# A change to a kernel

A Trainium2 kernel in raw Bass. Each change is traced through the code before it is run; then its result is given, and at the end why.

## The inputs

From the reference program:

~~~python
kernel_name = 'mk_conv_attn_hybrid_d2_conv_nhwc512_r2_d53e91'
~~~

The reference program's inputs, by name, type and shape:

~~~text
x: float32 [4, 32, 32, 256]
L0_conv_W_theta: float32 [256, 32]
L0_conv_b_theta: float32 [32]
L0_conv_W_phi: float32 [256, 32]
L0_conv_b_phi: float32 [32]
L0_conv_W_g: float32 [256, 32]
L0_conv_b_g: float32 [32]
L0_conv_W_out: float32 [32, 256]
L0_conv_b_out: float32 [256]
L1_attn_w_qkv: float32 [768, 256]
L1_attn_w_out: float32 [256, 256]
L1_attn_b_out: float32 [256]
L1_ffn_W_gate: float32 [256, 16]
L1_ffn_W1: float32 [16, 256, 512]
L1_ffn_W2: float32 [16, 512, 256]
~~~

## The kernel

This version passes the check below. Parts that the changes do not touch are left out, as marked.

~~~python
from contextlib import ExitStack
import concourse.bass as bass
from concourse import mybir
P = 128
ALU = mybir.AluOpType
ACT = mybir.ActivationFunctionType
AX = mybir.AxisListType
F32 = mybir.dt.float32
BF16 = mybir.dt.bfloat16
F32R = mybir.dt.float32r
I32 = mybir.dt.int32
U32 = mybir.dt.uint32
# ... lines 13 to 17 left out
class Chain:
    def __init__(self, sem, per_pass=0):
        self.sem, self.per_pass, self.n = sem, per_pass, 0
    def link(self, eng, ins, i=None):
        self.n += 1
        ins.then_inc(self.sem, 1)
        eng.wait_ge(self.sem, self.n if i is None else i * self.per_pass + self.n)
# ... lines 25 to 29 left out
):
    B, HH, WW, D = x.shape
    N = HH * WW
    T = B * N
    NT = N // P
    TT = T // P
    KC = D // P
    F = w_theta.shape[1]
    HD = D // HEADS
    M = P
    RUN = N // M
    GH = P // HD
    NG = HEADS // GH
    E, _, H = w1.shape
    HC = H // P
    BLOCKS = 2 * T // P + E - 1
    COLS = BLOCKS + 1
# ... lines 47 to 50 left out
    PLACE = [HEAD_AT.index(h) for h in range(HEADS)]
# ... lines 52 to 58 left out
    with ExitStack() as ctx:
        def sb(name, shape, dt=F32):
            return ctx.enter_context(nc.sbuf_tensor(name, shape, dt))
        def sem(name):
            return ctx.enter_context(nc.semaphore(name))
        PS = ctx.enter_context(nc.psum_tensor("PS", [P, 8, 512], F32))
        ident = sb("ident", [P, P])
        stacked_ident = sb("stacked_ident", [P, HD])
        ones = sb("ones", [P, P])
        lower = sb("lower", [P, P])
        low = sb("low", [P, 5696])
        wT_qkv = low[:, 0:1536].rearrange("p (c n) -> p c n", c=KC)
        wT_out1 = low[:, 1536:2048].rearrange("p (c n) -> p c n", c=KC)
        w_tpg = low[:, 2048:2240].rearrange("p (c n) -> p c n", c=KC)
        xm = low[:, 2304:2560].rearrange("p (c m) -> p c m", c=KC)
        wo0_sb = low[:, 2560:2816]
        bias_col = sb("bias_col", [P, 1])
        bo0 = low[:, 2816:3072]
        bo1 = low[:, 3072:3328]
        wgate_sb = sb("wgate_sb", [P, KC, HD])
# ... lines 79 to 85 stand in the diff
        x1 = arena[:, 4096:6144].rearrange("p (t d) -> p t d", d=D)
        xn = arena[:, 6144:8192].rearrange("p (t d) -> p t d", d=D)
        xT = arena[:, 8192:10240].rearrange("p (c n) -> p c n", c=KC)
        theta_parts = sb("theta_parts", [P, N], F32R)
        phi_parts = sb("phi_parts", [P, N], F32R)
        uppers = arena[:, 10240:11264]
        tpgT = arena[:, 12288:13312]
        Pm = arena[:, 13312:15360].rearrange("p (b n) -> p b n", b=2)
        PT = arena[:, 15360:17408].rearrange("p (b n) -> p b n", b=2)
# ... lines 95 to 99 left out
        RX = arena[:, 23552:25600].rearrange("p (g h r m) -> p g h r m", g=NG, h=GH, r=2)
        AT = arena[:, 26624:27648].rearrange("p (g n) -> p g n", g=NG)
        kl_bd = arena[:, 27648:28672].rearrange("p (g n) -> p g n", g=NG)
        misc = low[:, 3328:4352].rearrange("p (a n) -> p a n", a=4)
# ... lines 104 to 106 left out
        q_lm = low[:, 4608:4864].rearrange("p (g m) -> p g m", g=NG)
        OT = low[:, 4864:5376].rearrange("p (b n) -> p b n", b=2)
# ... lines 109 to 113 left out
        row_inv = sb("row_inv", [P, NT])
        small = sb("small", [P, 64])
        stats = sb("stats", [P, 8])
        minus_half = sb("minus_half", [P, 1])
        aggr = sb("aggr", [P, NT, 4])
        BW = COLS
        iota_i = sb("iota_i", [P, 256], I32)
        iota_e = sb("iota_e", [P, E])
        iota_blk = sb("iota_blk", [P, BW])
# ... lines 123 to 135 stand in the diff
        pos_i = sb("pos_i", [P, 3, TT * 2], I32)
        pos_lo = sb("pos_lo", [P, TT * 2], BF16)
# ... lines 138 to 150 stand in the diff
        hot_val = low[:, 4224:5504].bitcast(BF16).rearrange("p (b a j n) -> p b a j n", b=2, a=2, j=2 * ST)
        slot = sb("slot", [P, 4, BW])
        slot_i = sb("slot_i", [P, BW], I32)
        pick_i = sb("pick_i", [P, BW], I32)
        token_of = sb("token_of", [P, BW], I32)
        row_of = sb("row_of", [P, BW], I32)
        expert_of = sb("expert_of", [P, BW], I32)
        block_no = sb("block_no", [P, BW])
        first_of = sb("first_of", [P, 2, BW])
        release = sb("release", [P, BW, 4], I32)
        w1_sb = arena[:, 0:E * KC * H]
        w2_sb = arena[:, E * KC * H:E * (KC * H + HC * D)]
        xg = low[:, 0:4 * (D + 2)].rearrange("p (b d) -> p b d", b=4)
        xgT = low[:, 1040:1552].rearrange("p (b c n) -> p b c n", b=2, c=KC)
        w1_now = low[:, 1552:3600].rearrange("p (b n) -> p b n", b=2)
        hT = low[:, 3600:4624].rearrange("p (b c n) -> p b c n", b=2, c=HC)
        y_sb = low[:, 4624:5648].rearrange("p (b d) -> p b d", b=4)
# ... lines 168 to 180 left out
        dve_chain0 = Chain(sem("dve_chain0"))
# ... lines 182 to 219 left out
        gate_mm = sem("gate_mm")
        gate_ready = sem("gate_ready")
        xn_ready = sem("xn_ready")
        x2_done = sem("x2_done")
        xn_free = sem("xn_free")
        dev_ready = sem("dev_ready")
        dev2_ready = sem("dev2_ready")
        xn2_ready = sem("xn2_ready")
        xn2_stored = sem("xn2_stored")
# ... lines 229 to 239 stand in the diff
        tables_ready = sem("tables_ready")
        release_ready = sem("release_ready")
        scatter_ok = sem("scatter_ok")
        expert_dma = [sem(f"expert_dma{k}") for k in range(2)]
        experts_loaded = sem("experts_loaded")
        xg_loaded = [sem(f"xg_loaded{u}") for u in range(4)]
        y_stored = [sem(f"y_stored{u}") for u in range(4)]
        xt_mm = sem("xt_mm")
        xgT_ready = sem("xgT_ready")
# ... lines 249 to 255 left out
        gates_made = sem("gates_made")
        gates_stored = sem("gates_stored")
        out_stored = sem("out_stored")
        block = ctx.enter_context(nc.Block())
        def ahead(i, u, k):
            return not isinstance(i, int) or 4 * i + u + k < BLOCKS
        pieces = [(p, g, None) for p in ("scores", "transpose", "norm 1", "norm inf", "start") for g in range(NG)]
        pieces += [(k, g, pair) for k in range(PINV_ITERS - 1) for g in range(NG) for pair in range(2)]
        pieces += [(PINV_ITERS - 1, g, None) for g in range(NG)]
        n_pieces = len(pieces)
        assert n_pieces == 4 * NT
# ... lines 267 to 272 stand in the diff
        UNIT_BANK.update({-4: 4, -3: 5, -2: 6, -1: 7})
        UNIT_PREV = {6: 0, 7: 1, 10: 2, 11: 3, 12: 4, 13: 5, 14: 8, 15: 9, 20: 16, 21: 17, 22: 20, 23: 21}
        mm_count = lambda i, n: i * BULK + (FIRST + n + 1)
        dve_count = lambda i, n: i * (BULK // 2) + (FIRST // 2 + n // 2 + 1)
        act_count = lambda i, n: i * (BULK // 2) + (FIRST // 2 + (n + 1) // 2)
        UNITS = 3 * NT
        RAW = 13312
        def s_banks(u):
            return 4 if NT <= u < 2 * NT else (4, 6)[u % 2]
        passed = {e: sem(f"passed_{e}") for e in ("pool", "pe", "dve", "sp", "act")}
        def apart(eng, name):
            eng.sem_inc(passed[name], 1)
        @block.gpsimd
        def _(pool):
            link = lambda ins: pool_chain.link(pool, ins)
            link(pool.memset(ident[:], 0.0))
            link(pool.affine_select(out=ident[:], in_=ident[:], compare_op=ALU.not_equal, fill=1.0, base=0,
                                    pattern=[[-1, P]], channel_multiplier=1))
            link(pool.memset(stacked_ident[:], 0.0))
            for j in range(QUADS):
                link(pool.affine_select(out=stacked_ident[:], in_=stacked_ident[:], compare_op=ALU.not_equal,
                                        fill=1.0, base=-HD * j, pattern=[[-1, HD]], channel_multiplier=1))
            link(pool.memset(lower[:], 1.0))
            link(pool.affine_select(out=lower[:], in_=lower[:], compare_op=ALU.is_gt, fill=0.0, base=0,
                                    pattern=[[1, P]], channel_multiplier=-1))
            pool.memset(ones[:], 1.0).then_inc(consts_ready, 1)
            link(pool.memset(minus_half[:], -0.5))
            link(pool.iota(iota_i[:, 0:255], pattern=[[1, 255]], base=0, channel_multiplier=0))
            pool.iota(iota_i[:, 255:256], pattern=[[1, 1]], base=0, channel_multiplier=1).then_inc(consts_ready, 1)
# ... lines 302 to 304 left out
            def deviation(t, i):
                pool_steps.link(pool, pool.tensor_scalar(aggr[:, t, 2:3], aggr[:, t, 1:2], EPS_LN, None, ALU.add), i)
                return pool.tensor_tensor(aggr[:, t, 3:4], aggr[:, t, 2:3], minus_half[:], ALU.pow)
            def add_bias(j):
                pool.wait_ge(x_loaded, (j + 1) * 16)
                pool.tensor_tensor(xb, xs, bo0.unsqueeze(1).broadcast_to([P, NT, D]), ALU.add).then_inc(xb_ready, 1)
# ... lines 311 to 317 left out
            with pool.Fori(0, B) as i:
                for t in range(NT + 1):
                    if t < NT:
                        pool.wait_ge(x1_done, i * NT + t + 1)
                        apart(pool, "pool")
                        deviation(t, i).then_inc(dev_ready, 1)
                    if t >= 1:
                        pool.wait_ge(xn_ready, i * NT + t)
                        pool.tensor_tensor(x1[:, t - 1, :], x1[:, t - 1, :], bo1, ALU.add).then_inc(x1b_ready, 1)
                add_bias(i + 1)
                for t in range(NT):
                    pool.wait_ge(x2_done, i * NT + t + 1)
                    apart(pool, "pool")
# ... lines 331 to 333 left out
                of_sample = lambda rows: rows.rearrange("(b t p) d -> b p t d", p=P, t=NT)[i]
                pool.dma_start(of_sample(rows_dram)[:, :, 0:D], xn).then_inc(xn2_stored, 16)
                pool.dma_start(of_sample(out_rows), t2[:]).then_inc(out_stored, 16)
# ... lines 337 to 339 left out
            def gather(n):
                pool.indirect_dma_start(xg[:, n % 4, :], None, rows_dram,
                                        bass.IndirectOffsetOnAxis(ap=token_of[:, n:n + 1], axis=0)).then_inc(xg_loaded[n % 4], 16)
            def add_rows(n):
                if n + 4 < BLOCKS:
                    pool.wait_ge(xt_mm, n + 1)
                    pool.wait_ge(parts_made, n + 1)
                    gather(n + 4)
                pool.wait_ge(y_copied, n + 3)
                pool.wait_ge(scatter_ok, n + 1)
# ... lines 350 to 368 stand in the diff
                gather(n)
            pool.wait_ge(tables_ready, 1)
            for n in range(BLOCKS):
                add_rows(n)
        @block.sync
        def _(sp):
            load_x = lambda j: sp.dma_start(xs, x_dram.rearrange("p (b t) d -> b p t d", t=NT)[j]).then_inc(x_loaded, 16)
            load_x(0)
            c = lambda ap: ap.rearrange("(f o) -> f o", o=1)
# ... lines 378 to 390 left out
            sp.dma_start(wgate_sb[:, :, 0:E], w_gate.rearrange("(c p) e -> p c e", p=P)).then_inc(weights_loaded, 16)
            with sp.Fori(0, B - 1) as i:
# ... lines 393 to 395 left out
                apart(sp, "sp")
                load_x(i + 1)
            sp.wait_ge(x_loaded, B * 16)
            sp.sem_inc(x_loaded, 16)
            sp.wait_ge(sample_done, B)
            sp.wait_ge(xn2_stored, 16 * B)
# ... lines 402 to 404 left out
            for e in range(E):
                if e == 4:
                    sp.wait_ge(gates_made, 1)
                    sp.dma_start(rows_dram.rearrange("(t p) d -> p t d", p=P)[:, :, D:D + 2], gates[:]).then_inc(gates_stored, 16)
                loaded = expert_dma[e % len(expert_dma)]
                sp.dma_start(w1_sb.rearrange("p (e c h) -> p e c h", e=E, c=KC)[:, e],
                             w1.rearrange("e (c p) h -> p e c h", p=P)[:, e]).then_inc(loaded, 16)
                sp.dma_start(w2_sb.rearrange("p (e c d) -> p e c d", e=E, c=HC)[:, e],
# ... lines 413 to 415 left out
            for e in range(E - len(expert_dma) + 1, E):
# ... lines 417 to 422 left out
            with sp.Fori(4, BLOCKS) as n:
                landed = [sp.value_load(release[0:1, bass.ds(n, 1), u:u + 1].rearrange("p o u -> p (o u)"), min_val=16,
# ... lines 425 to 435 left out
        def _(pe):
            pe.wait_ge(consts_ready, 1)
            i = 0
            def bulk_free(n):
                if n in UNIT_PREV:
                    last = UNIT_PREV[n]
                    pe.wait_ge(bulk_act if last % 2 else bulk_dve, (act_count if last % 2 else dve_count)(i, last))
# ... lines 443 to 457 left out
            def turn_g(j):
                pe.wait_ge(tpg_ready, j * 2 + 2)
                apart(pe, "pe")
# ... lines 461 to 466 left out
            def scores(u, k):
# ... lines 468 to 470 left out
                elif k == 0 and NT < u <= 2 * NT:
                    pe.wait_ge(s_exp, i * UNITS + u)
                elif k == 0 and u >= 2:
# ... lines 474 to 477 left out
                elif u < 2 * NT:
# ... lines 479 to 482 left out
                else:
                    t = u - 2 * NT
                    for a in range(2):
                        rows = slice(R2 * a, R2 * a + R2)
# ... lines 487 to 510 left out
            with pe.Fori(0, B) as i:
# ... lines 512 to 523 left out
                def turn_inverses(t):
# ... lines 525 to 529 left out
                    for g in range(NG):
                        for j in range(QUADS):
                            h = g * GH + j
                            mm = pe.matmul(PS[HD * j:HD * j + HD, 0, g * P:(g + 1) * P], head_inv[:, t % 2, PLACE[h]:PLACE[h] + 1].broadcast_to([P, HD]),
# ... lines 534 to 557 left out
                def finish(u):
# ... lines 559 to 563 left out
                    elif u < 2 * NT:
# ... lines 565 to 622 left out
                for k in range(NG):
                    for a in range(2):
                        rows = slice(R2 * a, R2 * a + R2)
# ... lines 626 to 635 left out
                def inverse_piece(p, g, pair):
# ... lines 637 to 641 left out
                    elif p == "norm 1":
                        mm = pe.matmul(bank, ones[:], RX[:, g, :, 1, :], start=True, stop=True)
                    elif p == "norm inf":
                        mm = pe.matmul(bank, ones[:], AT[:, g, :], start=True, stop=True)
                    elif p == "start":
# ... lines 647 to 649 left out
                    elif p < PINV_ITERS - 1:
# ... lines 651 to 658 left out
                for s in range(NT + 1):
                    mine = slot_pieces.get(s, [])
# ... lines 661 to 670 left out
                    for piece in mine[0:2]:
# ... lines 672 to 674 left out
                    for piece in mine[2:]:
# ... lines 676 to 720 left out
                    mm.then_inc(gate_mm, 1)
                pe.wait_ge(xn2_ready, (i + 1) * NT)
                turn(22, xn, 1)
                turn_g(i + 1)
                bulk_done(23)
                gate()
                parts_ready(i + 1)
                for k in range(2):
                    scores(0, k)
# ... lines 730 to 751 stand in the diff
                pe.wait_ge(xg_loaded[b], 16 * (r + 1))
                transposes(pe, p, [xg[:, b, c * P:(c + 1) * P] for c in range(KC)]).then_inc(xt_mm, 1)
            def hidden(n, p, again):
                pe.wait_ge(xgT_ready, n + 1)
                pe.wait_ge(w1_staged, n + 1)
                if again:
                    pe.wait_ge(gelu_done, n - 1)
                for hc in range(HC):
                    for c in range(KC):
# ... lines 761 to 763 left out
            def rows_out(n, p, e):
                pe.wait_ge(gelu_done, n + 1)
                pe.wait_ge(y_copied, n + 1)
                for c in range(HC):
                    mm = pe.matmul(PS[:, 6 + p, 0:D], hT[:, p, c, :], w2_sb[:, bass.ds(e * (HC * D) + c * D, D)],
                                   start=c == 0, stop=c == HC - 1)
                mm.then_inc(y_mm, 1)
            def expert_block(i, u, again=True):
                p = u % 2
                n = i * 4 + u
                if ahead(i, u, 1):
                    hidden(n + 1, 1 - p, again or u >= 1)
# ... lines 776 to 783 left out
            with pe.Fori(1, ROUNDS) as i:
# ... lines 785 to 789 left out
        def _(act):
# ... lines 791 to 793 left out
            def bulk(n, dst, scale=1.0):
                act.wait_ge(bulk_mm, mm_count(i, n))
                act.activation(dst, PS[:, UNIT_BANK[n], :], ACT.Identity, scale=scale).then_inc(bulk_act, 1)
# ... lines 797 to 800 left out
            def parts(j, half):
                cols = slice(half * 512, half * 512 + 512)
# ... lines 803 to 813 left out
            with act.Fori(0, B) as i:
                def exponentials(u):
# ... lines 816 to 824 left out
                    else:
                        for h in range(HEADS):
                            o = h * M
                            ins = act.activation(Pm[:, u % 2, o:o + M], src[:, o:o + M], ACT.Exp, bias=neg_max[:, u % 2, h:h + 1],
                                                 accum_out=head_sum[:, u % 2, h:h + 1])
                        ins.then_inc(s_exp, 1)
# ... lines 831 to 844 left out
                bulk(3, qT[:, 1, 0:512], scale=HD ** -0.5)
                bulk(5, kT[:, 1, 0:512])
                bulk(7, xT[:, 1, 512:1024])
                bulk(9, qT[:, 1, 512:1024], scale=HD ** -0.5)
# ... lines 849 to 862 left out
                    if s == NT - 1:
                        bulk(17, x0T[:, 1, 0:512])
                bulk(19, xT[:, 1, 0:512])
                bulk(21, x0T[:, 1, 512:1024])
                for half in range(2):
                    tpg_out(i + 1, half)
                parts(i + 1, 0)
                bulk(23, xT[:, 1, 512:1024])
                parts(i + 1, 1)
# ... lines 872 to 889 stand in the diff
                act.wait_ge(experts_loaded, e + 1)
                if again:
                    act.wait_ge(h_mm, n - 1)
                apart(act, "act")
                act.copy(w1_now[:, p, :], w1_sb[:, bass.ds(e * (KC * H), KC * H)]).then_inc(w1_staged, 1)
            def gelu(i, u, again=True):
                p = u % 2
                n = i * 4 + u
                act.wait_ge(h_mm, n + 1)
                if again or u >= 2:
                    act.wait_ge(y_mm, n - 1)
                apart(act, "act")
                act.activation(hT[:, p].rearrange("p c n -> p (c n)"), PS[:, 2 + p, :], ACT.Gelu).then_inc(gelu_done, 1)
# ... lines 903 to 908 left out
            with act.Fori(1, ROUNDS) as i:
# ... lines 910 to 912 left out
                gelu(ROUNDS, u)
        @block.vector
        def _(dve):
            dve.memset(wgate_sb[:], 0.0).then_inc(wgate_cleared, 1)
            dve_chain0.link(dve, dve.memset(arena[:, 27648:28672], 0.0))
            dve.memset(small[:, 0:1], 0.0).then_inc(padded, 1)
            dve.wait_ge(consts_ready, 2)
            dve.tensor_copy(iota_e[:], iota_i[:, 0:E])
            dve.tensor_scalar(iota_blk[:], iota_i[:, 0:BW], float(P), None, ALU.mult)
# ... lines 922 to 932 stand in the diff
                dve.wait_ge(bulk_mm, mm_count(i, n))
                src = PS[:, UNIT_BANK[n], :]
                if scale is not None:
                    cp = dve.tensor_scalar(dst, src, scale, None, ALU.mult)
                else:
                    cp = dve.tensor_copy(dst, src)
                cp.then_inc(bulk_dve, 1)
            def maxima(u, pass_no=None):
                dve.wait_ge(s_mm, (i if pass_no is None else pass_no) * UNITS + u + 1)
# ... lines 942 to 947 left out
                dve.tensor_reduce(dst, src, AX.X, ALU.max, negate=True).then_inc(s_max, 1)
            def parts(j, half):
                cols = slice(half * 512, half * 512 + 512)
# ... lines 951 to 954 left out
                for dst, quarters, rows in ((theta_parts, (2, 3), slice(0, F)), (phi_parts, (1, 3), slice(F, 2 * F))):
                    for q in quarters:
                        ins = dve.tensor_tensor(dst[F * q:F * q + F, cols], tpgT[rows, cols], uppers[rows, cols], ALU.subtract)
                ins.then_inc(parts_dve, 1)
# ... lines 959 to 962 left out
            bulk(-2, x0T[:, 0, 512:1024])
            for half in range(2):
                parts(0, half)
            maxima(0)
            for n in range(4):
                dve.wait_ge(prep_mm, n + 1)
                for r in (2 * n, 2 * n + 1):
                    src = PS[:, n, (r % 2) * D:(r % 2 + 1) * D].rearrange("p (c m) -> p c m", c=KC)
                    dst = wT_qkv[:, :, r * P:(r + 1) * P] if r < 6 else wT_out1[:, :, (r - 6) * P:(r - 5) * P]
# ... lines 972 to 977 stand in the diff
                    u = 2 * NT + t
                    dve.wait_ge(s_exp, i * UNITS + u + 1)
                    if t >= 2:
                        dve.wait_ge(inv_mm, i * NT + t - 1)
                    dve.reciprocal(head_inv[:, t % 2, :], head_sum[:, u % 2, :]).then_inc(inv_ready, 1)
                def turned(t):
                    u = 2 * NT + t
                    dve.wait_ge(t_mm, i * UNITS + u + 1)
                    dve.wait_ge(pv_mm, i * UNITS + u - 1)
                    dve.tensor_copy(PT[:, u % 2, 512:1024], PS[:, 3, :]).then_inc(t_dve, 1)
                def out_t(u):
# ... lines 989 to 993 left out
                    else:
                        dve.wait_ge(inv_copied, i * NT + u - 2 * NT + 1)
                        dve.tensor_tensor(OT[:, u % 2, :], PS[:, 0, 256:512], inv_T[:, u % 2, :], ALU.mult).then_inc(ot_ready, 1)
                def moments(row, t, done):
                    link(dve.bn_stats(stats[:, 0:6], row))
                    apart(dve, "dve")
                    dve.bn_aggr(aggr[:, t, 0:2], stats[:, 0:6]).then_inc(done, 1)
                def norm(row, t):
                    return dve.tensor_scalar(xn[:, t, :], row, aggr[:, t, 0:1], aggr[:, t, 3:4], ALU.subtract, ALU.mult)
# ... lines 1003 to 1010 left out
                def rows0(t):
                    u = t
                    link(dve.reciprocal(row_inv[:, t:t + 1], row_sum[:, t:t + 1]))
                    dve.wait_ge(pr_mm, i * UNITS + u + 1)
                    dve.scalar_tensor_tensor(x1[:, t, :], PS[:, 1, 0:D], row_inv[:, t:t + 1], xb[:, t, :],
                                             ALU.mult, ALU.add).then_inc(pr_used, 1)
                    dve.wait_ge(pr_used, i * UNITS + u + 1)
                    moments(x1[:, t, :], t, x1_done)
                def rows1(t):
# ... lines 1020 to 1022 left out
                    dve.tensor_tensor(t2_row(t), PS[:, 1, 0:D], x1[:, t, :], ALU.add).then_inc(pr_used, 1)
                    dve.wait_ge(pr_used, i * UNITS + u + 1)
                    apart(dve, "dve")
# ... lines 1026 to 1028 left out
                for s in range(NT + 2):
# ... lines 1030 to 1041 left out
                    if s == NT:
                        bulk(2, qT[:, 0, 0:512], scale=HD ** -0.5)
# ... lines 1044 to 1048 left out
                for c in range(KC):
                    ins = dve.tensor_reduce(xm[:, c, :], xT[:, c, :].rearrange("p (m r) -> p m r", r=RUN), AX.X, ALU.add)
                ins.then_inc(xm_ready, 1)
                bulk(8, qT[:, 0, 512:1024], scale=HD ** -0.5)
                bulk(10, kT[:, 0, 512:1024])
                dve.wait_ge(lm_mm, i + 1)
                for j in range(GH):
                    rows = slice(HD * j, HD * j + HD)
                    sums = PS[rows, 6, :].rearrange("p (a g m) -> p a g m", a=2, g=NG)
                    dve.tensor_scalar(kl_bd[rows, :, j * M:(j + 1) * M], sums[:, 1], 1.0 / RUN, None, ALU.mult)
                for a in range(2):
                    dve.tensor_scalar(q_lm_turned[R2 * (1 - a):R2 * (2 - a)].rearrange("p g m -> p (g m)"),
                                      PS[R2 * a:R2 * (a + 1), 6, 0:NG * M], HD ** -0.5 / RUN, None, ALU.mult)
                dve.tensor_scalar(q_lm.rearrange("p g m -> p (g m)"), PS[:, 6, 0:NG * M], HD ** -0.5 / RUN, None, ALU.mult).then_inc(lm_ready, 1)
                scale_c = small[:, 8:16]
                heads = lambda ap: ap.rearrange("p (h m) -> p h m", m=M)
                spread = lambda ap: ap.unsqueeze(2).broadcast_to([P, GH, M])
                for g in range(NG):
                    bank = heads(PS[:, PIECE_BANK[g + 1], :])
                    dve.wait_ge(pinv_mm, i * n_pieces + g + 1)
                    link(dve.tensor_reduce(small[:, 16 + 4 * g:20 + 4 * g], bank, AX.X, ALU.max, negate=True))
                    dve.tensor_tensor(RX[:, g, :, 1, :], bank, spread(small[:, 16 + 4 * g:20 + 4 * g]), ALU.add).then_inc(pinv_in, 1)
                bulk(12, v[:, 0:2, :].rearrange("p t d -> p (t d)"))
                maxima(NT)
                for g in range(NG):
                    dve.wait_ge(pinv_exp, i * NG + g + 1)
                    link(dve.tensor_reduce(small[:, 56 + 4 * g:60 + 4 * g], RX[:, g, :, 1, :], AX.X, ALU.add))
                    link(dve.reciprocal(small[:, 24:28], small[:, 56 + 4 * g:60 + 4 * g]))
                    dve.tensor_tensor(RX[:, g, :, 1, :], RX[:, g, :, 1, :], spread(small[:, 24:28]), ALU.mult).then_inc(pinv_ev, 1)
                    if g == 0:
                        bulk(14, v[:, 4:6, :].rearrange("p t d -> p (t d)"))
                def inverse_piece(p, g, pair):
                    k = piece_no[(p, g, pair)]
                    dve.wait_ge(pinv_mm, i * n_pieces + k)
                    done = lambda ins: ins.then_inc(pinv_ev, 1)
# ... lines 1084 to 1086 left out
                    elif p == "norm 1":
                        done(dve.tensor_reduce(small[:, 28 + 4 * g:32 + 4 * g], heads(bank), AX.X, ALU.max))
                    elif p == "norm inf":
                        link(dve.tensor_reduce(small[:, 36:40], heads(bank), AX.X, ALU.max))
                        link(dve.tensor_tensor(small[:, 40:44], small[:, 28 + 4 * g:32 + 4 * g], small[:, 36:40], ALU.mult))
                        link(dve.reciprocal(scale_c[:, g * GH:(g + 1) * GH], small[:, 40:44]))
                        done(dve.tensor_scalar(small[:, 48 + 4 * g:52 + 4 * g], scale_c[:, g * GH:(g + 1) * GH], -1.0, None, ALU.mult))
                    elif p == "start":
                        for h in range(GH):
                            ins = dve.scalar_tensor_tensor(RX[:, g, h, 0, :], bank[:, h * M:(h + 1) * M],
                                                           small[:, 48 + 4 * g + h:49 + 4 * g + h], ident[:], ALU.mult, ALU.add)
                        done(ins)
                    elif p < PINV_ITERS - 1:
                        src = bank.rearrange("p (h r m) -> p h r m", r=2, m=M)
                        mine = RX[:, g, 2 * pair:2 * pair + 2]
                        dve.tensor_copy(mine[:, :, 0, :], src[:, :, 0, :])
                        done(dve.tensor_tensor(mine[:, :, 1, :], src[:, :, 1, :], mine[:, :, 1, :], ALU.add))
                    else:
                        done(dve.tensor_tensor(A, heads(bank), A, ALU.add))
                for s in range(NT + 2):
# ... lines 1107 to 1109 left out
                    if s >= 2:
                        h = s - 2
                        link(dve.reciprocal(row_inv[:, h:h + 1], row_sum[:, h:h + 1]))
                        dve.wait_ge(pr_mm, i * UNITS + NT + h + 1)
                        dve.tensor_scalar(W_sb[:, h, :], PS[:, 0, 256:256 + HD], row_inv[:, h:h + 1], None, ALU.mult).then_inc(pr_used, 1)
                    mine = slot_pieces.get(s, [])
                    for piece in mine[0:1]:
                        inverse_piece(*piece)
                    if s < NT:
# ... lines 1119 to 1124 stand in the diff
                        inverse_piece(*piece)
                for s in range(NT + 2):
                    if s < NT:
                        dve.wait_ge(inv_mm, i * NT + s + 1)
                        dve.tensor_copy(inv_T[:, s % 2, :], PS[:, 0, 0:D]).then_inc(inv_copied, 1)
                        turned(s)
                    if s == 0:
                        dve.wait_ge(y_head_mm, i + 1)
                        dve.tensor_tensor(Y_sb, PS[:, 1, 0:D].rearrange("p (h d) -> p h d", d=HD),
                                          scale_c.unsqueeze(2).broadcast_to([P, HEADS, HD]), ALU.mult).then_inc(y_head_ready, 1)
# ... lines 1135 to 1147 left out
                        if s >= 3:
                            norm1(s - 3)
                norm1(NT - 1)
                parts(i + 1, 0)
                bulk(22, xT[:, 0, 512:1024])
                parts(i + 1, 1)
                g_out(i + 1)
                dve.wait_ge(gate_mm, 2 * i + 1)
                dve.tensor_copy(gateT, PS[:, 3, 0:D]).then_inc(gate_ready, 1)
# ... lines 1157 to 1224 stand in the diff
            dve.tensor_scalar(expert_of[:], slot[:, 2, :], float(E - 1), None, ALU.min)
            dve.wait_ge(sel_used, TT // ST)
            link(dve.tensor_copy(slot[:, 1, 0:COLS], PS[:, 2, 0:COLS]))
            link(dve.scalar_tensor_tensor(slot[:, 0, 0:COLS], PS[:, 2, COLS:2 * COLS], 256.0, slot[:, 1, 0:COLS], ALU.mult, ALU.add))
            dve.tensor_scalar(slot_i[:], slot[:, 0, :], -1.0, 0.0, ALU.add, ALU.max)
            link(dve.tensor_scalar(slot[:, 1, :], slot[:, 0, :], 0.0, float(NO_ROW), ALU.is_equal, ALU.mult))
            dve.tensor_scalar(token_of[:], slot_i[:], 1, None, ALU.logical_shift_right).then_inc(tokens_ready, 1)
            link(dve.tensor_scalar(pick_i[:], slot_i[:], 1, None, ALU.bitwise_and))
            link(dve.tensor_copy(slot[:, 3, :], token_of[:]))
            dve.tensor_tensor(row_of[:], slot[:, 3, :], slot[:, 1, :], ALU.add)
            link(dve.tensor_copy(pick_of[:, :, 1], pick_i[:]))
            link(dve.tensor_scalar(pick_of[:, :, 0], pick_of[:, :, 1], -1.0, 1.0, ALU.mult, ALU.add))
# ... lines 1237 to 1239 left out
            def first_blocks():
# ... lines 1241 to 1243 left out
                link(dve.tensor_tensor(first_of[:, 0, :], first_of[:, 0, :], block_no[:], ALU.mult))
                link(dve.tensor_tensor_scan(first_of[:, 1, :], first_of[:, 0, :], zero_col[:].broadcast_to([P, BW]), 4.0, ALU.max, ALU.add))
                for u in range(4):
                    ins = dve.tensor_scalar(release[:, :, u], first_of[:, 1, :], float(3 - u), None, ALU.add)
                link(ins)
                dve.tensor_scalar(release[:], release[:], 2, 4, ALU.logical_shift_right, ALU.logical_shift_left).then_inc(release_ready, 1)
            def rows_turned(n, p, u):
                dve.wait_ge(xt_mm, n + 1)
                dve.tensor_tensor(gate_parts[:, u, :], xg[:, u, D:D + 2],
                                  pick_of[:, bass.ds(n, 1), :].rearrange("p o k -> p (o k)"), ALU.mult).then_inc(parts_made, 1)
                dve.tensor_copy(xgT[:, p].rearrange("p c n -> p (c n)"), PS[:, p, 0:D]).then_inc(xgT_ready, 1)
                dve.wait_ge(parts_made, n + 1)
                dve.tensor_tensor(slot_gate[:, u:u + 1], gate_parts[:, u, 0:1], gate_parts[:, u, 1:2], ALU.add).then_inc(gate_picked, 1)
# ... lines 1257 to 1259 left out
            def rows_weighed(i, u, again):
# ... lines 1261 to 1265 left out
                if again:
                    dve.wait_ge(y_stored[u], i * 16)
                dve.tensor_scalar(y_sb[:, u, :], PS[:, 6 + p, 0:D], slot_gate[:, u:u + 1], None, ALU.mult).then_inc(y_copied, 1)
            for u in range(4):
                rows_weighed(0, u, False)
            with dve.Fori(1, ROUNDS) as i:
# ... lines 1272 to 1296 left out
~~~

## The check

Each version is built for the chip and then run in the instruction-level simulator with its race detector on. The run must end, and the outputs must be finite and agree with the reference within bounds. A version can fail by a data race, a semaphore race, a deadlock, NaN or inf, wrong values, a read of memory that it has not written, or a refusal by the build. The simulator fills memory that was never written with NaN and refuses most reads of bytes that still belong to an earlier tile.

## Change 1, to the kernel above

~~~diff
--- before.py
+++ after.py
@@ -79,7 +79,9 @@
         wk_turned = sb("wk_turned", [P, KC, NG, P])
         q_lm_turned = sb("q_lm_turned", [P, NG, M])
         t2 = sb("t2", [P, NT, D])
-        logits = sb("logits", [P, TT, E])
+        RT = TT + NT
+        real = slice(NT, RT)
+        logits = sb("logits", [P, RT, E])
         arena = sb("arena", [P, 32 * 1024])
         xs = arena[:, 0:2048].rearrange("p (t d) -> p t d", d=D)
         xb = arena[:, 2048:4096].rearrange("p (t d) -> p t d", d=D)
@@ -123,13 +125,20 @@
         iota_lo = sb("iota_lo", [P, P], BF16)
         iota_hi = sb("iota_hi", [P, COLS], BF16)
         row_no = sb("row_no", [P, 2])
-        tile_no = sb("tile_no", [P, TT, 2], BF16)
         zero_col = sb("zero_col", [P, 1])
-        lower_h = sb("lower_h", [P, P], BF16)
+        warm = sb("warm", [P, 1])
         ones_h = sb("ones_h", [P, P], BF16)
-        top = sb("top", [P, TT, 8])
-        top_i = sb("top_i", [P, TT, 8], U32)
-        pick = sb("pick", [P, TT, 2])
+        logits_now = sb("logits_now", [P, NT, E])
+        top_now = sb("top_now", [P, NT, 8])
+        top = sb("top", [P, RT, 2])
+        top_i = sb("top_i", [P, NT, 8], U32)
+        pick = sb("pick", [P, NT, 2])
+        oh = sb("oh", [P, RT, 2, E], BF16)
+        both = sb("both", [P, RT * E], BF16)
+        cum = sb("cum", [P, RT * E], BF16)
+        base = sb("base", [P, B, E], BF16)
+        restart = sb("restart", [P, E * NT], BF16)
+        below_h = sb("below_h", [P, P], BF16)
         gates = sb("gates", [P, TT, 2])
         prob_sum = sb("prob_sum", [P, 2, TT])
         pos = sb("pos", [P, TT * 2])
@@ -138,13 +147,10 @@
         pos_hi = sb("pos_hi", [P, TT * 2], BF16)
         col_e = sb("col_e", [P, 6, E])
         col_ei = sb("col_ei", [P, E], I32)
-        total = low[:, 0:512]
         run = low[:, 512:1024]
         ended = low[:, 0:BW * E].rearrange("p (n e) -> p n e", e=E)
-        oh = low[:, 1024:1536].bitcast(BF16).rearrange("p (t k e) -> p t k e", k=2, e=E)
-        both = low[:, 1536:1792].bitcast(BF16)
         weighed = low[:, 1536:2560].rearrange("p (t k e) -> p t k e", k=2, e=E)
-        probs = low[:, 2560:3072].rearrange("p (t e) -> p t e", e=E)
+        probs = low[:, 0:512].rearrange("p (t e) -> p t e", e=E)
         ST = 4
         hot_lo = low[:, 2560:3584].bitcast(BF16).rearrange("p (b j n) -> p b j n", b=2, j=2 * ST)
         hot_hi = low[:, 3584:4224].bitcast(BF16).rearrange("p (b j n) -> p b j n", b=2, j=2 * ST)
@@ -229,11 +235,15 @@
         sample_done = sem("sample_done")
         probs_in = sem("probs_in")
         probs_exp = sem("probs_exp")
-        hot_ready = sem("hot_ready")
+        routed = sem("routed")
+        kept = sem("kept")
+        count_mm = sem("count_mm")
+        base_ready = sem("base_ready")
         rank_mm = sem("rank_mm")
         hi_ready = sem("hi_ready")
         rows_scaled = sem("rows_scaled")
-        tiles_scaled = sem("tiles_scaled")
+        tiles_act = sem("tiles_act")
+        tiles_dve = sem("tiles_dve")
         tokens_ready = sem("tokens_ready")
         sel_ready = sem("sel_ready")
         sel_used = sem("sel_used")
@@ -267,6 +277,8 @@
         slot_pieces = {h: pieces[NG + 4 * h:NG + 4 * h + 4] for h in range(NT)}
         PIECE_BANK = {n + 1: (7, 1)[n] if n < NG else (1, 6)[n % 2] for n in range(n_pieces)}
         piece_no = {pg: n + 1 for n, pg in enumerate(pieces)}
+        ROUTE = 2 * NT + 4
+        sample_total = lambda j: cum[:].rearrange("p (j e t) -> p j e t", e=E, t=NT)[:, j + 1, :, NT - 1]
         BULK = 24
         FIRST = 4
         UNIT_BANK = dict(enumerate([6, 7, 4, 5, 2, 3, 6, 7, 0, 1, 4, 5, 2, 3, 0, 1, 4, 5, 6, 7, 4, 5, 4, 5]))
@@ -350,19 +362,6 @@
                 pool.indirect_dma_start(out_rows, bass.IndirectOffsetOnAxis(ap=row_of[:, n:n + 1], axis=0),
                                         y_sb[:, n % 4, :], None, bounds_check=T - 1, oob_is_err=False,
                                         compute_op=ALU.add).then_inc(y_stored[n % 4], 16)
-            def scale_tiles(s, b, again):
-                pool.wait_ge(hi_ready, s + 1)
-                if again:
-                    pool.wait_ge(sel_used, s - 1)
-                apart(pool, "pool")
-                tiles = tile_no[:].rearrange("p t k -> p (t k)")[:, bass.ds(s * (2 * ST), 2 * ST)]
-                pool.tensor_tensor(hot_val[:, b, 1], hot_hi[:, b], tiles.unsqueeze(2).broadcast_to([P, 2 * ST, COLS]),
-                                   ALU.mult).then_inc(tiles_scaled, 1)
-            for b in range(2):
-                scale_tiles(b, b, False)
-            with pool.Fori(1, TT // ST // 2) as i:
-                for b in range(2):
-                    scale_tiles(2 * i + b, b, True)
             pool.wait_ge(tokens_ready, 1)
             pool.wait_ge(gates_stored, 16)
             for n in range(4):
@@ -730,22 +729,25 @@
                 pe.wait_ge(gate_ready, i + 1)
                 apart(pe, "pe")
                 transposes(pe, 1, [gateT[:, b * P:(b + 1) * P] for b in range(2)]).then_inc(gate_mm, 1)
-            pe.wait_ge(hot_ready, 1)
-            pe.matmul(PS[:, 0, :], lower_h[:], both, start=True, stop=True)
-            pe.matmul(PS[:, 1, :], ones_h[:], both, start=True, stop=True).then_inc(rank_mm, 1)
+            pe.wait_ge(routed, (B + 1) * ROUTE)
+            pe.matmul(PS[:, 0, :], below_h[:], both[:, E * NT:E * RT], start=True, stop=False)
+            pe.matmul(PS[:, 0, :], ones_h[:], cum[:, E * NT:E * RT], start=False, stop=False)
+            for j in range(B):
+                mm = pe.matmul(PS[:, 1, 0:E], ones_h[:], sample_total(j), start=j == 0, stop=j == B - 1)
+            mm.then_inc(count_mm, 1)
+            pe.wait_ge(base_ready, 1)
+            pe.matmul(PS[:, 0, :], ones_h[:], base[:].unsqueeze(3).broadcast_to([P, B, E, NT]), start=False, stop=True).then_inc(rank_mm, 1)
             def place(s, b, first=False):
                 pe.wait_ge(sel_ready, s + 1)
                 pe.wait_ge(rows_scaled, s + 1)
-                pe.wait_ge(tiles_scaled, s + 1)
+                pe.wait_ge(tiles_act, s + 1)
+                pe.wait_ge(tiles_dve, s + 1)
                 for j in range(2 * ST):
                     mm = pe.matmul(PS[:, 2, 0:2 * COLS], hot_lo[:, b, j, :], hot_val[:, b, :, j, :],
                                    start=first and j == 0, stop=False, skip_group_check=True)
                 mm.then_inc(sel_used, 1)
-            for b in range(2):
-                place(b, b, first=b == 0)
-            with pe.Fori(1, TT // ST // 2) as i:
-                for b in range(2):
-                    place(2 * i + b, b)
+            for s in range(TT // ST):
+                place(s, s % 2, first=s == 0)
             pe.wait_ge(tables_ready, 1)
             expert = lambda n: pe.value_load(expert_of[0:1, bass.ds(n, 1)], min_val=0, max_val=E - 1)
             def turn_rows(b, r, p):
@@ -872,18 +874,20 @@
             act.wait_ge(probs_in, 1)
             act.activation(probs, probs, ACT.Exp)
             act.activation(gates[:], gates[:], ACT.Exp).then_inc(probs_exp, 1)
-            def scale_rows(s, b, again):
+            def scale_tile(s, t):
+                b = s % 2
+                return act.activation(hot_val[:, b, 1, 2 * t:2 * t + 2, :], hot_hi[:, b, 2 * t:2 * t + 2, :], ACT.Copy,
+                                      scale=float(s * ST + t))
+            for s in range(TT // ST):
                 act.wait_ge(hi_ready, s + 1)
-                if again:
+                if s >= 2:
                     act.wait_ge(sel_used, s - 1)
                 for k in range(2):
-                    ins = act.activation(hot_val[:, b, 0, k::2, :], hot_hi[:, b, k::2, :], ACT.Copy, scale=row_no[:, k:k + 1])
+                    ins = act.activation(hot_val[:, s % 2, 0, k::2, :], hot_hi[:, s % 2, k::2, :], ACT.Copy, scale=row_no[:, k:k + 1])
                 ins.then_inc(rows_scaled, 1)
-            for b in range(2):
-                scale_rows(b, b, False)
-            with act.Fori(1, TT // ST // 2) as i:
-                for b in range(2):
-                    scale_rows(2 * i + b, b, True)
+                scale_tile(s, 0)
+                scale_tile(s, 1).then_inc(tiles_act, 1)
+            act.activation(warm[:], zero_col[:], ACT.Gelu)
             act.wait_ge(tables_ready, 1)
             def stage_w1(n, p, again):
                 e = act.value_load(expert_of[0:1, bass.ds(n, 1)], min_val=0, max_val=E - 1)
@@ -922,11 +926,13 @@
             dve.tensor_copy(block_no[:], iota_i[:, 0:BW])
             dve.tensor_copy(iota_lo[:], iota_i[:, 0:P])
             dve.tensor_copy(iota_hi[:], iota_i[:, 0:COLS])
-            dve.tensor_copy(tile_no[:], iota_i[:, 0:TT].unsqueeze(2).broadcast_to([P, TT, 2]))
+            dve.memset(logits_now[:], 0.0)
+            dve_chain0.link(dve, dve.memset(restart[:], 1.0))
+            dve.memset(restart[:].rearrange("p (e t) -> p e t", t=NT)[:, :, 0:1], 0.0)
             for k in range(2):
                 dve.tensor_scalar(row_no[:, k:k + 1], iota_i[:, 255:256], 2.0, float(k + 1), ALU.mult, ALU.add)
             dve.memset(zero_col[:], 0.0)
-            dve.tensor_copy(lower_h[:], lower[:])
+            dve.tensor_tensor(below_h[:], lower[:], ones[:], ALU.subtract)
             dve_chain0.link(dve, dve.tensor_copy(ones_h[:], ones[:]))
             i = 0
             def bulk(n, dst, scale=None):
@@ -972,6 +978,37 @@
                     cp = dve.tensor_copy(dst, src)
                 cp.then_inc(prep_copied, 1)
             g_out(0)
+            of_sample = lambda ap, j: ap[:, bass.ds(j * (E * NT), E * NT)]
+            def top_two(j, t):
+                dve.max(out=top_now[:, t, :], in_=logits_now[:, t, :]).then_inc(routed, 1)
+            def index(j, t):
+                dve.wait_ge(routed, j * ROUTE + t + 1)
+                apart(dve, "dve")
+                dve.max_index(out=top_i[:, t, :], in_max=top_now[:, t, :], in_values=logits_now[:, t, :]).then_inc(routed, 1)
+            def keep(j):
+                dve.tensor_copy(logits[:, bass.ds(j * NT, NT), :], logits_now[:])
+                dve.tensor_copy(top[:, bass.ds(j * NT, NT), :], top_now[:, :, 0:2]).then_inc(kept, 1)
+            def picks(j):
+                dve.wait_ge(routed, j * ROUTE + 2 * NT)
+                apart(dve, "dve")
+                dve.tensor_copy(pick[:], top_i[:, :, 0:2]).then_inc(routed, 1)
+            def one_hots(j):
+                dve.wait_ge(routed, j * ROUTE + 2 * NT + 1)
+                apart(dve, "dve")
+                dve.tensor_tensor(oh[:, bass.ds(j * NT, NT)].rearrange("p t k e -> p (t k) e"),
+                                  iota_e[:].unsqueeze(1).broadcast_to([P, 2 * NT, E]),
+                                  pick[:].rearrange("p t k -> p (t k)").unsqueeze(2).broadcast_to([P, 2 * NT, E]),
+                                  ALU.is_equal).then_inc(routed, 1)
+            def either(j):
+                dve.wait_ge(routed, j * ROUTE + 2 * NT + 2)
+                apart(dve, "dve")
+                mine = oh[:, bass.ds(j * NT, NT)]
+                dve.tensor_tensor(of_sample(both, j).rearrange("p (e t) -> p t e", t=NT), mine[:, :, 0, :], mine[:, :, 1, :],
+                                  ALU.add).then_inc(routed, 1)
+            def counted(j):
+                dve.wait_ge(routed, j * ROUTE + 2 * NT + 3)
+                apart(dve, "dve")
+                dve.tensor_tensor_scan(of_sample(cum, j), restart[:], of_sample(both, j), 0.0, ALU.mult, ALU.add).then_inc(routed, 1)
             with dve.Fori(0, B) as i:
                 link = lambda ins: dve_steps.link(dve, ins, i)
                 def inverses(t):
@@ -1119,6 +1156,21 @@
                         maxima(NT + s + 1)
                     for piece in mine[1:2]:
                         inverse_piece(*piece)
+                    if s < 2:
+                        for t in range(4 * s, 4 * s + 4):
+                            top_two(i, t)
+                    elif s < 4:
+                        for t in range(4 * (s - 2), 4 * (s - 2) + 4):
+                            index(i, t)
+                    elif s == 4:
+                        picks(i)
+                        keep(i)
+                    elif s == 5:
+                        one_hots(i)
+                    elif s == 6:
+                        either(i)
+                    elif s == 7:
+                        counted(i)
                     if 1 <= s <= NT:
                         out_t(NT + s - 1)
                     for piece in mine[2:]:
@@ -1157,68 +1209,72 @@
                 maxima(0, i + 1)
                 dve.wait_ge(gate_mm, 2 * i + 2)
                 for b in range(2):
-                    ins = dve.tensor_copy(logits[:, bass.ds(i * NT, NT), :].rearrange("p (j b) e -> p b j e", b=2)[:, b],
+                    ins = dve.tensor_copy(logits_now[:].rearrange("p (j b) e -> p b j e", b=2)[:, b],
                                           PS[:, 1, b * P:(b + 1) * P].rearrange("p (j e) -> p j e", e=HD)[:, :, 0:E])
                 link(ins)
                 dve.memset(small[:, 4:5], 0.0).then_inc(sample_done, 1)
                 dve_steps.close()
             link = lambda ins: dve_chain2.link(dve, ins)
             spread = lambda ap, n: ap.unsqueeze(2).broadcast_to([ap.shape[0], ap.shape[1], n])
-            for t in range(TT):
-                ins = dve.max(out=top[:, t, :], in_=logits[:, t, :])
-            link(ins)
-            dve.tensor_tensor(gates[:], top[:, :, 0:2], spread(top[:, :, 0], 2), ALU.subtract)
-            dve.tensor_tensor(probs, logits[:], spread(top[:, :, 0], E), ALU.subtract).then_inc(probs_in, 1)
-            for t in range(TT):
-                ins = dve.max_index(out=top_i[:, t, :], in_max=top[:, t, :], in_values=logits[:, t, :])
-            link(ins)
-            link(dve.tensor_copy(pick[:], top_i[:, :, 0:2]))
-            link(dve.tensor_tensor(oh.rearrange("p t k e -> p (t k) e"), iota_e[:].unsqueeze(1).broadcast_to([P, 2 * TT, E]),
-                                   spread(pick[:].rearrange("p t k -> p (t k)"), E), ALU.is_equal))
-            by_t = lambda ap: ap.rearrange("p (t e) -> p t e", e=E)
-            dve.tensor_tensor(by_t(both), oh[:, :, 0, :], oh[:, :, 1, :], ALU.add).then_inc(hot_ready, 1)
+            for t in range(NT):
+                top_two(B, t)
+            dve.wait_ge(routed, B * ROUTE + NT)
+            keep(B)
+            dve.wait_ge(kept, B + 1)
+            dve.tensor_tensor(gates[:], top[:, real, 0:2], spread(top[:, real, 0], 2), ALU.subtract)
+            dve.tensor_tensor(probs, logits[:, real, :], spread(top[:, real, 0], E), ALU.subtract).then_inc(probs_in, 1)
+            for t in range(NT):
+                index(B, t)
+            picks(B)
+            one_hots(B)
+            either(B)
+            counted(B)
+            dve.memset(base[:, 0, :], 0.0)
+            dve.tensor_copy(base[:, 1, :], sample_total(0))
+            link(dve.tensor_tensor(base[:, 2, :], sample_total(0), sample_total(1), ALU.add))
+            dve.tensor_tensor(base[:, 3, :], base[:, 2, :], sample_total(2), ALU.add).then_inc(base_ready, 1)
             dve.wait_ge(probs_exp, 1)
             link(dve.tensor_reduce(prob_sum[:, 0, :], probs, AX.X, ALU.add))
             link(dve.reciprocal(prob_sum[:, 1, :], prob_sum[:, 0, :]))
             dve.tensor_tensor(gates[:], gates[:], spread(prob_sum[:, 1, :], 2), ALU.mult).then_inc(gates_made, 1)
-            dve.wait_ge(rank_mm, 1)
-            by_e = lambda ap: ap.rearrange("p (e t) -> p e t", e=E)
-            counts = PS[:, 1, :].rearrange("p (t e) -> p e t", e=E)
-            link(dve.tensor_copy(by_e(total), counts))
-            link(dve.tensor_tensor_scan(run, total, zero_col[:].broadcast_to([P, TT * E]), 0.0, ALU.add, ALU.add))
-            link(dve.tensor_tensor(total, run, total, ALU.subtract))
-            first, last = by_e(total)[:, :, 0], by_e(run)[:, :, TT - 1]
-            link(dve.tensor_tensor(col_e[:, 0, :], last, first, ALU.subtract))
-            link(dve.tensor_scalar(col_ei[:], col_e[:, 0, :], float(P - 1), None, ALU.add))
+            by_t = lambda ap: ap.rearrange("p (t e) -> p t e", e=E)
+            dve.wait_ge(count_mm, 1)
+            link(dve.tensor_scalar(col_ei[:], PS[:, 1, 0:E], float(P - 1), None, ALU.add))
             link(dve.tensor_scalar(col_ei[:], col_ei[:], 7, 7, ALU.logical_shift_right, ALU.logical_shift_left))
             link(dve.tensor_copy(col_e[:, 1, :], col_ei[:]))
             link(dve.tensor_tensor_scan(col_e[:, 2, :], col_e[:, 1, :], zero_col[:].broadcast_to([P, E]), 0.0, ALU.add, ALU.add))
             link(dve.tensor_tensor(col_e[:, 3, :], col_e[:, 2, :], col_e[:, 1, :], ALU.subtract))
-            link(dve.tensor_tensor(col_e[:, 4, :], col_e[:, 3, :], first, ALU.subtract))
-            link(dve.tensor_tensor(by_e(total), by_e(total), spread(col_e[:, 4, :], TT), ALU.add))
-            link(dve.tensor_tensor(by_t(run), by_t(PS[:, 0, :]), by_e(total).rearrange("p e t -> p t e"), ALU.add))
-            link(dve.tensor_tensor(weighed, oh, by_t(run).unsqueeze(2).broadcast_to([P, TT, 2, E]), ALU.mult))
+            dve.wait_ge(rank_mm, 1)
+            by_sample = lambda ap: ap.rearrange("p (j e t) -> p j e t", j=B, e=E)
+            for j in range(B):
+                ins = dve.tensor_tensor(by_t(run)[:, j * NT:(j + 1) * NT], by_sample(PS[:, 0, :])[:, j].rearrange("p e t -> p t e"),
+                                        col_e[:, 3, :].unsqueeze(1).broadcast_to([P, NT, E]), ALU.add)
+            link(ins)
+            link(dve.tensor_tensor(weighed, oh[:, real], by_t(run).unsqueeze(2).broadcast_to([P, TT, 2, E]), ALU.mult))
             link(dve.tensor_reduce(pos[:], weighed.rearrange("p t k e -> p (t k) e"), AX.X, ALU.add))
             link(dve.tensor_copy(pos_i[:, 0], pos[:]))
             dve.tensor_scalar(pos_i[:, 1], pos_i[:, 0], P - 1, None, ALU.bitwise_and)
             link(dve.tensor_scalar(pos_i[:, 2], pos_i[:, 0], 7, None, ALU.logical_shift_right))
             dve.tensor_copy(pos_lo[:], pos_i[:, 1])
             link(dve.tensor_copy(pos_hi[:], pos_i[:, 2]))
-            def select(s, b, again):
-                mine = bass.ds(s * (2 * ST), 2 * ST)
+            def select(s):
+                b = s % 2
+                mine = slice(s * (2 * ST), (s + 1) * (2 * ST))
                 row_of_all = lambda ap, n: ap[:].unsqueeze(1).broadcast_to([P, 2 * ST, n])
-                if again:
+                if s >= 2:
                     dve.wait_ge(rows_scaled, s - 1)
-                    dve.wait_ge(tiles_scaled, s - 1)
+                    dve.wait_ge(tiles_act, s - 1)
                     dve.wait_ge(sel_used, s - 1)
                 dve.tensor_tensor(hot_hi[:, b], row_of_all(iota_hi, COLS), spread(pos_hi[:, mine], COLS),
                                   ALU.is_equal).then_inc(hi_ready, 1)
                 dve.tensor_tensor(hot_lo[:, b], row_of_all(iota_lo, P), spread(pos_lo[:, mine], P), ALU.is_equal).then_inc(sel_ready, 1)
-            for b in range(2):
-                select(b, b, False)
-            with dve.Fori(1, TT // ST // 2) as i:
-                for b in range(2):
-                    select(2 * i + b, b, True)
+                dve.wait_ge(hi_ready, s + 1)
+                for t in range(2, ST):
+                    ins = dve.tensor_scalar(hot_val[:, b, 1, 2 * t:2 * t + 2, :], hot_hi[:, b, 2 * t:2 * t + 2, :], float(s * ST + t), None,
+                                            ALU.mult)
+                ins.then_inc(tiles_dve, 1)
+            for s in range(TT // ST):
+                select(s)
             link(dve.tensor_tensor(ended, spread(iota_blk[:], E), col_e[:, 2, :].unsqueeze(1).broadcast_to([P, BW, E]), ALU.is_ge))
             dve.memset(slot[:, 0, :], 0.0)
             link(dve.tensor_reduce(slot[:, 2, :], ended, AX.X, ALU.add))
~~~

### Trace

1. The hunks in order.
 - Buffers: `RT = TT + NT`, `real`, a longer `logits`. `tile_no` and `lower_h` go. New or reshaped are `warm`, `logits_now`, `top_now`, `top`, `top_i`, `pick`, `oh`, `both`, `cum`, `base`, `restart`, `below_h`.
 - `low` views: `total` goes, `oh` and `both` leave `low`, `probs` moves to 0:512.
 - Semaphores: `hot_ready` and `tiles_scaled` go. `routed`, `kept`, `count_mm`, `base_ready`, `tiles_act`, `tiles_dve` come. `ROUTE` and `sample_total` are added.
 - Pool: `scale_tiles` is removed.
 - PE: rank and count matmuls in banks 0 and 1, and a static `place` loop into bank 2.
 - ACT: a static scaling loop, `scale_tile`, and a Gelu into `warm`.
 - DVE: new constants, routing helpers, routing spread over s=0..7 of the second `s` loop, a rewritten tail and `select`.

2. Sizes. `xs` gives NT·D=2048, and `low` gives D=256, so NT=8. The old `both` holds 512 bf16, so TT·E=512. `w1_sb` and `w2_sb` fill the 32768 arena columns at E=16. Hence TT=32, B=4, RT=40, BLOCKS=79, COLS=80. Added bytes per partition: 512+4+512+256+2560+1280+1280+128+256+256=7044. Removed: 128+256+704+768+192=2048. Growth is 4996 bytes. Printed tensors come to roughly 190 KiB against about 208 KiB usable, but some allocations are left out, so no exact total can be formed.

3. Does `routed` count to the constants? One pass gives 8 maxima, 8 indices, then picks, one_hots, either, counted: 20. `ROUTE = 2 * NT + 4` is 20.
 - Pass 0: s=0,1 raise it to 8. `index(0,0)` waits 1, `index(0,7)` waits 8. Indices raise it to 16, `picks` waits 16, `one_hots` 17, `either` 18, `counted` 19, ending at 20.
 - Pass 2 begins at 40; `picks(2)` waits 56.
 - The final call begins at 80 and ends at 100, which is PE's `(B + 1) * ROUTE`.
 All increments come from DVE, whose queue the Trainium skill's PSUM page calls strict FIFO. No foreign increment can satisfy a wait early.

4. Which sample lands where? Pass i routes what pass i-1 left in `logits_now`. Pass 0 routes the zeros from `dve.memset(logits_now[:], 0.0)` into slot 0, which `real = slice(NT, RT)` excludes. Passes 1, 2, 3 fill slots 1..3 with samples 0..2, and `keep(B)` and the final calls fill slot 4. Ties among zeros can affect only slot 0.

5. Are same-engine reads ordered? The skill warns that DVE's DRAIN does not protect a read after a write. Each stage waits on its producer: `index` on its maximum, `picks` on all indices, `one_hots` on `pick`, `either` on `oh`, `counted` on `both`. `keep(i)` comes after the wait in `picks`, so `top_now` has landed. In the tail, `dve.wait_ge(routed, B * ROUTE + NT)` is 88, and `kept` reaches 5 before `gates` and `probs` read `top`. `logits_now` is written before `link(ins)` at the pass end, so the next pass's maxima see it. These accesses are ordered.

6. Is the scan right? `restart` is 1 except t=0 of each expert, and its two memsets are separated by a chain link. The scan computes restart·state + both, giving the inclusive count over t for each expert. Its order `(e t)` matches how `either` writes. Values reach 8, exact in bf16. The output is bf16; the Trainium skill does not say whether a builder check objects to a scan writing it. That is a residual risk, not a fault on the page.

7. Rank arithmetic. `lower[k,m]` is 1 for m>k. `below_h` is lower minus ones: 0 for m>k, -1 for m≤k. The first matmul gives minus the count of partitions k≥m in tile t. Ones times `cum` gives all counts through tile t. The sum is earlier tiles plus k<m, the strict rank. `base[:, j]` adds samples before j: 0, s0, s0+s1, s0+s1+s2, at most 24, exact. B=4 matches the four hand-written rows. The link between rows 2 and 3 covers the read of `base[:, 2, :]`.

8. PSUM. Bank 0 opens with `start=True`, then bank 1 has its own group. The last bank 0 matmul uses `start=False, stop=True`. The groups sit in different banks, so neither `first_mm` clears the other's bits. DVE reads bank 1 after `count_mm`, while PE may write bank 0 only; bank 0 is read after `rank_mm`. The moving operand `[P, 4, 16, 8]` has 512 elements and a zero last step, in three free dims. It matches the bank's 512 columns. PE needs `base_ready` and DVE raises it before any wait on PE in that tail, so no cycle.

9. Positions. `col_ei` takes the count plus 127 straight from bank 1. Its rounded prefix sum gives `col_e[:, 3]`. `by_sample(PS[:, 0, :])[:, j]` becomes `[P,8,16]` in `(t, e)` order and goes to `run` tiles 8j..8j+7. The old chain's subtraction of `first` is not needed because rank is now per expert from zero. Then `weighed` uses `oh[:, real]`, 32 tiles. Shapes agree.

10. Does `probs` at `low[:, 0:512]` overwrite live `wT_qkv`? DVE writes it after `gate_mm` reaches 2B. MATMULs complete in program order, so projection units before the last gate are finished. After the gate the printed calls include `parts_ready`, `scores(0, k)` and the `transposes` of `gateT`; `parts_ready`'s body is left out, while `w_tpg` begins at 2048. `run` starts at 512. `ended` overwrites `probs` after the linked `prob_sum` reduction. `xg` waits for `tokens_ready`, later still. No overlap is live.

11. Selection for s=0, 4, 7. `hi_ready` is s+1. ACT writes `hot_val[:, b, 0]` and rows 0..3 of half 1; DVE writes rows 4..7, disjoint. PE waits `rows_scaled`, `tiles_act`, `tiles_dve` at s+1. At s=4, reuse of b=0 needs use 2 finished: DVE waits 3 on `rows_scaled`, `tiles_act`, `sel_used`, and ACT waits `sel_used` 3. DVE's own read of `hot_hi` waits `hi_ready` s+1. Scales `s * ST + t` run 0..31, equal to the old `tile_no`. At s=7 `sel_used` becomes 8, which DVE awaits as `TT // ST`. The counts close.

12. With Pool's `scale_tiles` gone, are its waits missed? The gather still waits `tokens_ready`, raised after `sel_used` 8. `hot_lo` covers `bo0` and `bo1`, which Pool read before the last deviations. The DVE wait for those lies in omitted lines, and the old `probs` needed it sooner. `warm` reads `zero_col`, written by DVE long before `hi_ready`; nothing reads `warm`.

13. No fault appears. The riskiest new access is PE's read of `cum`, `both` and `base`; it is closed by `pe.wait_ge(routed, (B + 1) * ROUTE)` and `pe.wait_ge(base_ready, 1)`. What remains is a builder refusal over the bf16 scan, or space. The forecast is that the version passes.

Verdict before the run: it passes the check (chance of passing: 82 in 100).

### Result

The version passed the check. It also gave the right result on a Trainium2 chip.

## Why change 1 passed

A near version failed with a data race:

~~~text
RaceCondition: Single-core race (core 0)
WRITE(low) without proper synchronization with prior op WRITE(low) which is Activation instruction #525, but this WRITE is only synchronized with Activation instructions through #524.
Prior Instruction I-3606 : ACT Activation wait:S[probs_in]>=1 out=[dt.float32@low_set+2560:[[5696, 128], [1, 512]]] in=[dt.float32@low_set+2560:[[5696, 128], [1, 512]], 0, 1, 0] func=ActivationFunctionType.Exp 
Current Instruction I-5068 : DVE TensorTensor out=[dt.bfloat16@low_set+5120:[[11392, 128], [1, 1024]]] in=[dt.bfloat16@iota_lo_set:[[128, 128], [0, 8], [1, 128]], dt.bfloat16@pos_lo_set:[[64, 128], [1, 8], [0, 128]]] op=AluOpType.is_equal  update:S[sel_ready]++1
~~~

From that version to this one (the hunks that bear on the fault; one other is left out):

~~~diff
--- before.py
+++ after.py
@@ -151,5 +151,5 @@
         ended = low[:, 0:BW * E].rearrange("p (n e) -> p n e", e=E)
         weighed = low[:, 1536:2560].rearrange("p (t k e) -> p t k e", k=2, e=E)
-        probs = low[:, 2560:3072].rearrange("p (t e) -> p t e", e=E)
+        probs = low[:, 0:512].rearrange("p (t e) -> p t e", e=E)
         ST = 4
         hot_lo = low[:, 2560:3584].bitcast(BF16).rearrange("p (b j n) -> p b j n", b=2, j=2 * ST)
@@ -1225,12 +1230,12 @@
             either(B)
             counted(B)
-            keep(B)
             dve.memset(base[:, 0, :], 0.0)
             dve.tensor_copy(base[:, 1, :], sample_total(0))
             link(dve.tensor_tensor(base[:, 2, :], sample_total(0), sample_total(1), ALU.add))
             dve.tensor_tensor(base[:, 3, :], base[:, 2, :], sample_total(2), ALU.add).then_inc(base_ready, 1)
-            dve.wait_ge(kept, B + 1)
-            dve.tensor_tensor(gates[:], top[:, real, 0:2], spread(top[:, real, 0], 2), ALU.subtract)
-            dve.tensor_tensor(probs, logits[:, real, :], spread(top[:, real, 0], E), ALU.subtract).then_inc(probs_in, 1)
+            dve.wait_ge(probs_exp, 1)
+            link(dve.tensor_reduce(prob_sum[:, 0, :], probs, AX.X, ALU.add))
+            link(dve.reciprocal(prob_sum[:, 1, :], prob_sum[:, 0, :]))
+            dve.tensor_tensor(gates[:], gates[:], spread(prob_sum[:, 1, :], 2), ALU.mult).then_inc(gates_made, 1)
             by_t = lambda ap: ap.rearrange("p (t e) -> p t e", e=E)
             dve.wait_ge(count_mm, 1)
@@ -1271,8 +1276,4 @@
             for s in range(TT // ST):
                 select(s)
-            dve.wait_ge(probs_exp, 1)
-            link(dve.tensor_reduce(prob_sum[:, 0, :], probs, AX.X, ALU.add))
-            link(dve.reciprocal(prob_sum[:, 1, :], prob_sum[:, 0, :]))
-            dve.tensor_tensor(gates[:], gates[:], spread(prob_sum[:, 1, :], 2), ALU.mult).then_inc(gates_made, 1)
             link(dve.tensor_tensor(ended, spread(iota_blk[:], E), col_e[:, 2, :].unsqueeze(1).broadcast_to([P, BW, E]), ALU.is_ge))
             dve.memset(slot[:, 0, :], 0.0)
~~~

The weak spot is the reuse of `low` while ACT still computes. DVE fills `probs` and raises `probs_in`, then ACT rewrites `probs` in place with Exp. `select(0)` later writes `hot_lo[:, 0]`, which is `low` columns 2560 to 3071.

In the near version `probs` was `low[:, 2560:3072]`, the same bytes, and `dve.wait_ge(probs_exp, 1)` stood after the `select` loop. The message names this pair: the ACT Exp waiting on `probs_in` at `low_set+2560`, and the DVE `is_equal` writing bf16 `low_set+5120`, which is also float column 2560. DVE was ordered with ACT only through #524, and the Exp is #525.

The passing version separates them twice. `probs` is `low[:, 0:512]`, outside `hot_lo`, and DVE waits `probs_exp` before it builds `run` and calls `select`. From the code, either edit alone orders or separates this pair; neither alone was run. In the kernel before the change, `probs` also lay at 2560, but DVE waited `probs_exp` before the rank work. `ended` covers columns 0 to 1279, so it now overlaps `probs`; it follows that wait and the linked reduction.

The deciding rule is from the code and the Trainium skill's overview: engines run in parallel and are ordered only by semaphores.

The trace in hindsight. The forecast was right. Step 10 decided it, yet closed only part of the risk: it checked `wT_qkv`, `run`, `ended` and `xg`, but never set the Exp on `probs` against `hot_lo`, nor quoted `dve.wait_ge(probs_exp, 1)`. Step 13 ranked `cum`, `both` and `base` as riskiest and missed this pair.

Step 12 is false where it says of `bo0` and `bo1` that "the old `probs` needed it sooner": old `probs` was 2560:3072, covering `bo0` (2816:3072) but not `bo1` (3072:3328). The same step relied on a DVE wait in left-out lines, and step 10 on the unseen body of `parts_ready`.

The result settles the doubts of steps 2 and 6: the allocation fits, and the build accepts the scan writing bf16.

To carry over. When scratch views of one buffer are moved, or the wait on another engine's in-place update is moved later, list every later writer of those columns and find the semaphore wait that stands before the first of them.
